# A change to a kernel

A Trainium2 kernel in Tile for eight cores. Each change is traced through the code before it is run; then its result is given, and at the end why.

## The inputs

From the reference program:

~~~python
kernel_name = 'mk_seq_preln_d1_jaxref_r8_f32816'
~~~

The reference program's inputs, by name, type and shape, before any split over the cores:

~~~text
L0_attn_x: bfloat16 [2, 1024, 128]
L0_attn_norm_w: bfloat16 [128]
L0_attn_Wq: bfloat16 [128, 128]
L0_attn_Wk: bfloat16 [128, 128]
L0_attn_Wv: bfloat16 [128, 128]
L0_attn_Wqf: bfloat16 [8, 16]
L0_attn_Wkf: bfloat16 [8, 16]
L0_attn_Wout: bfloat16 [256, 128]
L0_ffn_Wgate: bfloat16 [128, 8]
L0_ffn_bgate: bfloat16 [8]
L0_ffn_W1: bfloat16 [8, 128, 256]
L0_ffn_b1: bfloat16 [8, 256]
L0_ffn_W2: bfloat16 [8, 128, 256]
L0_ffn_b2: bfloat16 [8, 256]
L0_ffn_Wg: bfloat16 [8, 256, 256]
L0_ffn_bg: bfloat16 [8, 256]
L0_ffn_Wl: bfloat16 [8, 256, 256]
L0_ffn_bl: bfloat16 [8, 256]
L0_ffn_W3: bfloat16 [8, 256, 128]
L0_ffn_b3: bfloat16 [8, 128]
~~~

## The kernel

This version passes the check below.

~~~python
import numpy as np
import ml_dtypes
import concourse.bass as bass
import concourse.tile as tile
from concourse import mybir
BF = mybir.dt.bfloat16
F32 = mybir.dt.float32
ALU = mybir.AluOpType
ACT = mybir.ActivationFunctionType
AX = mybir.AxisListType
PSUM = bass.MemoryType.PSUM
GROUP = [list(range(8))]
NEG = -1.0e30
PR = mybir.dt.float32r
QK = mybir.dt.float32r
def input_shard_spec() -> dict[str, tuple]:
    return {}
def _consts():
    p = np.arange(128)
    ident = np.eye(128, dtype=np.float32)
    q = p % 64
    kk = p
    ok = (kk[None, :] >= q[:, None]) & (kk[None, :] <= q[:, None] + 64)
    ok_first = ok & ~((p[:, None] < 64) & (kk[None, :] < 64))
    ms = np.where(ok, 0.0, NEG).astype(np.float32)
    ms_first = np.where(ok_first, 0.0, NEG).astype(np.float32)
    bm16 = (p[:, None] // 8 == np.arange(16)[None, :]).astype(np.float32)
    m4 = ((p[:, None] % 32) // 8 == np.arange(4)[None, :]).astype(np.float32)
    common = np.concatenate([ident, ms, ms.T, bm16, m4], axis=1)
    per = []
    for r in range(8):
        first = r % 4 == 0
        w = np.array([1.0 if (s // 4 == r // 4 and s < r) else 0.0 for s in range(8)], np.float32)
        a = ms_first if first else ms
        per.append(np.concatenate([a, a.T, np.broadcast_to(w, (128, 8))], axis=1))
    bf = ml_dtypes.bfloat16
    return common.astype(bf), np.stack(per).astype(bf)
def kernel(tc: tile.TileContext, ins: dict, outs: list) -> None:
    nc = tc.nc
    full = lambda t: t[tuple([slice(None)] * len(t.shape))]
    out = full(outs[0]).rearrange("b t d -> (b t) d")
    I = {k.replace("L0_attn_", "").replace("L0_ffn_", ""): full(v) for k, v in ins.items()}
    x = I["x"].rearrange("b t d -> (b t) d")
    common_np, per_np = _consts()
    cdram = nc.inline_tensor(common_np, name="cconst")
    pdram = nc.inline_tensor(per_np, name="pconst")
    with (
        tc.sbuf_pool(name="wt", bufs=1) as wp,
        tc.sbuf_pool(name="work", bufs=1) as sp,
        tc.sbuf_pool(name="loop", bufs=3) as lp,
    ):
        warm = wp.tile([128, 512], BF, name="warm")
        nc.vector.memset(warm[:], 0.0)
        pid = nc.sync.partition_id()
        xs = wp.tile([128, 3, 128], BF, name="xs")
        nc.sync.dma_start(out=xs[:, 0:2, :], in_=x[bass.ds(pid * 256, 256), :].rearrange("(c p) d -> p c d", p=128))
        halo = (pid * 4 + 31) % 32
        nc.sync.dma_start(out=xs[0:64, 2, :], in_=x[bass.ds(halo * 64, 64), :])
        wfT = wp.tile([16, 20], BF, name="wfT")
        nc.scalar.dma_start(out=wfT[:, 0:8], in_=I["Wqf"].rearrange("a b -> b a"))
        nc.scalar.dma_start(out=wfT[:, 8:16], in_=I["Wkf"].rearrange("a b -> b a"))
        cst = wp.tile([128, 404], BF, name="cst")
        nc.scalar.dma_start(out=cst[:], in_=cdram[:, :])
        wqkv = wp.tile([128, 3, 128], BF, name="wqkv")
        nc.scalar.dma_start(out=wqkv[:, 0, :], in_=I["Wq"])
        nc.gpsimd.dma_start(out=wqkv[:, 1, :], in_=I["Wk"])
        nc.gpsimd.dma_start(out=wqkv[:, 2, :], in_=I["Wv"])
        nw_b = wp.tile([128, 1], BF, name="nw_b")
        nc.sync.dma_start(out=nw_b[:], in_=I["norm_w"].rearrange("(p o) -> p o", o=1))
        pst = wp.tile([128, 264], BF, name="pst")
        nc.sync.dma_start(out=pst[:], in_=pdram[bass.ds(pid, 1), :, :].rearrange("o p f -> p (o f)"))
        nc.scalar.preload_act_table_set("natural_log_exp_and_others")
        vaug = sp.tile([128, 4, 16, 9], BF, name="vaug")
        nc.gpsimd.memset(vaug[:, :, :, 8:9], 1.0)
        eps5 = wp.tile([128, 1], F32, name="eps5")
        nc.gpsimd.memset(eps5[:], 1e-5)
        ones = wp.tile([128, 128], BF, name="ones")
        nc.gpsimd.memset(ones[:], 1.0)
        eighth = wp.tile([128, 256], BF, name="eighth")
        nc.gpsimd.memset(eighth[:], 0.125)
        epsz = wp.tile([128, 2, 16], F32, name="epsz")
        nc.gpsimd.memset(epsz[:, 0, :], 1e-6)
        nc.gpsimd.memset(epsz[:, 1, :], 0.0)
        cmp_ = sp.tile([128, 2, 64], F32, name="cmp")
        nc.gpsimd.memset(cmp_[:, 1, :], 0.0)
        wout = wp.tile([128, 2, 128], BF, name="wout")
        bias_r = wp.tile([64, 128], BF, name="bias_r")
        b3 = wp.tile([8, 128], BF, name="b3")
        wgate_b = wp.tile([128, 8], BF, name="wgate_b")
        bgate_b = wp.tile([128, 8], BF, name="bgate_b")
        w1 = wp.tile([128, 8, 256], BF, name="w1")
        w2 = wp.tile([128, 8, 256], BF, name="w2")
        wg = wp.tile([128, 8, 2, 256], BF, name="wg")
        wl = wp.tile([128, 8, 2, 256], BF, name="wl")
        w3 = wp.tile([128, 8, 2, 128], BF, name="w3")
        def load_experts(a, b):
            e = slice(a, b)
            return [
                nc.sync.dma_start(out=w2[:, e], in_=I["W2"][e].rearrange("e h f -> h e f")),
                nc.sync.dma_start(out=w1[:, e], in_=I["W1"][e].rearrange("e h f -> h e f")),
                nc.sync.dma_start(out=wg[:, e], in_=I["Wg"][e].rearrange("e (k p) f -> p e k f", p=128)),
                nc.sync.dma_start(out=wl[:, e], in_=I["Wl"][e].rearrange("e (k p) f -> p e k f", p=128)),
                nc.sync.dma_start(out=w3[:, e], in_=I["W3"][e].rearrange("e (k p) f -> p e k f", p=128)),
            ]
        load_experts(0, 2)
        load_experts(2, 4)
        nc.sync.dma_start(out=wout[:], in_=I["Wout"].rearrange("(k p) d -> p k d", p=128))
        nc.sync.dma_start(out=wgate_b[:], in_=I["Wgate"])
        nc.sync.dma_start(out=bgate_b[:], in_=I["bgate"].rearrange("(o e) -> o e", o=1).broadcast_to([128, 8]))
        for n, nm in enumerate(["b1", "b2", "bg", "bl"]):
            nc.sync.dma_start(out=bias_r[16 * n : 16 * n + 16, :], in_=I[nm].rearrange("e (t f) -> (e t) f", f=128))
        nc.sync.dma_start(out=b3[:], in_=I["b3"])
        wdiag = wp.tile([128, 8, 128], F32, name="wdiag")
        wpre = sp.tile([128, 8], F32, name="wpre")
        ident = cst[:, 0:128]
        ms1, mt1 = cst[:, 128:256], cst[:, 256:384]
        bm16, m4b = cst[:, 384:400], cst[:, 400:404]
        ms0, mt0, wpre_b = pst[:, 0:128], pst[:, 128:256], pst[:, 256:264]
        msk = [(ms0, mt0), (ms1, mt1)]
        kT = sp.tile([128, 320], BF, name="kT")
        qT = sp.tile([128, 256], BF, name="qT")
        gT = sp.tile([128, 256], BF, name="gT")
        kTm = sp.tile([128, 4, 320], BF, name="kTm")
        gTm = sp.tile([128, 2, 4, 128], BF, name="gTm")
        qTm = sp.tile([128, 4, 256], QK, name="qTm")
        kTf = sp.tile([128, 320], QK, name="kTf")
        qf = sp.tile([128, 5, 256], BF, name="qf")
        base = sp.tile([128, 2, 128], F32, name="base")
        allst = sp.tile([128, 8, 64], F32, name="allst")
        m4 = wp.tile([128, 4], F32, name="m4")
        identf = wp.tile([128, 128], F32, name="identf")
        kf = sp.tile([128, 2, 6, 16, 8], BF, name="kf")
        tmp_s = sp.tile([128, 2, 7, 4, 9], F32, name="tmp_s")
        ktok = sp.tile([128, 2, 16, 12], BF, name="ktok")
        def spin(dst, n, cols=512):
            for _ in range(n):
                nc.tensor.matmul(dst, warm[:, 0:128], warm[:, 0:cols], start=True, stop=True, skip_group_check=True)
        with tc.tile_pool(name="pp", bufs=1, space=PSUM) as pp:
            for i in range(8):
                if i != 5:
                    pp.tile([128, 512], F32, name=f"pb{i}", tag=f"b{i}")
                else:
                    pw_ = pp.tile([128, 512], F32, name=f"pb{i}", tag=f"b{i}")
            def bank(i, shape, dt=F32):
                return pp.tile(shape, dt, name=f"pb{i}", tag=f"b{i}")
            spin(pw_[:], 9)
            nc.vector.tensor_copy(m4[:], m4b)
            wf_rep = sp.tile([16, 16, 8], BF, name="wf_rep")
            nc.vector.tensor_copy(wf_rep[:], wfT[:, 0:8].unsqueeze(1).broadcast_to([16, 16, 8]))
            nc.vector.tensor_copy(wfT[:, 16:20], wfT[:, 8:12])
            kf_rep = sp.tile([16, 16, 12], BF, name="kf_rep")
            nc.vector.tensor_copy(kf_rep[:], wfT[:, 8:20].unsqueeze(1).broadcast_to([16, 16, 12]))
            nc.gpsimd.tensor_copy(identf[:], ident)
            nw = wp.tile([128, 1], F32, name="nw")
            nc.vector.tensor_copy(nw[:], nw_b[:])
            p = bank(0, [128, 128], BF)
            nc.tensor.transpose(p[:], wqkv[:, 0, :], ident)
            wqT = sp.tile([128, 128], PR, name="wqT")
            nc.scalar.copy(wqT[:], p[:])
            p = bank(1, [128, 192])
            nc.tensor.matmul(p[:], wf_rep[:].rearrange("p a b -> p (a b)"), kf_rep[:].rearrange("p a b -> p (a b)"), start=True, stop=True)
            bd = sp.tile([128, 16, 12], PR, name="bd")
            nc.vector.tensor_tensor(bd[:], p[:].rearrange("p (a b) -> p a b", a=16), bm16.unsqueeze(2).broadcast_to([128, 16, 12]), ALU.mult)
            p = bank(2, [128, 192])
            nc.tensor.matmul(p[:], wqT[:], bd[:].rearrange("p a b -> p (a b)"), start=True, stop=True)
            spin(pw_[:], 4)
            wn = sp.tile([128, 2, 128], PR, name="wn")
            nc.scalar.copy(wn[:], wqkv[:, 0:2, :])
            w12 = sp.tile([128, 320], PR, name="w12")
            nc.gpsimd.tensor_copy(w12[:, 0:192].rearrange("p (a b) -> p a b", a=16)[:, :, 0:8], wqkv[:, 1, :].rearrange("p (a b) -> p a b", a=16))
            nc.gpsimd.tensor_copy(w12[:, 0:192].rearrange("p (a b) -> p a b", a=16)[:, :, 8:12], wqkv[:, 1, :].rearrange("p (a b) -> p a b", a=16)[:, :, 0:4])
            nc.gpsimd.tensor_copy(w12[:, 192:320], wqkv[:, 2, :])
            w6 = sp.tile([128, 5, 16, 8], PR, name="w6")
            pw = p[:].rearrange("p (a b) -> p a b", a=16)
            nc.scalar.copy(w6[:, 0], pw[:, :, 0:8])
            for d in range(1, 5):
                nc.scalar.mul(w6[:, d], pw[:, :, d : d + 8], 0.25 if d == 4 else 0.5)
            st6 = sp.tile([128, 3, 6], F32, name="st6")
            mv = sp.tile([128, 3, 2], F32, name="mv")
            nc.vector.memset(mv[64:128, 2, :], 1.0)
            for c, n in ((0, 128), (1, 128), (2, 64)):
                nc.vector.bn_stats(st6[0:n, c, :], xs[0:n, c, :])
                nc.vector.bn_aggr(mv[0:n, c, :], st6[0:n, c, :])
            rh = sp.tile([128, 3], F32, name="rh")
            nc.vector.tensor_scalar(rh[:], mv[:, :, 1], 1.0 + 1e-6, 1e-11, ALU.mult, ALU.add)
            nc.scalar.activation(rh[:], rh[:], ACT.Ln)
            nc.scalar.activation(rh[:], rh[:], ACT.Exp, scale=-0.5)
            h = sp.tile([128, 3, 128], F32, name="h")
            for c, n in ((0, 128), (1, 128), (2, 64)):
                nc.vector.tensor_scalar(h[0:n, c, :], xs[0:n, c, :], mv[0:n, c, 0:1], rh[0:n, c : c + 1], ALU.subtract, ALU.mult)
            hT = sp.tile([128, 320], PR, name="hT")
            p = bank(4, [128, 320])
            nc.tensor.transpose(p[:, 64:192], h[:, 0, :], identf[:])
            nc.tensor.transpose(p[:, 192:320], h[:, 1, :], identf[:])
            nc.tensor.transpose(p[:, 0:64], h[0:64, 2, :], identf[0:64, 0:64])
            spin(pw_[:], 3)
            nc.vector.tensor_scalar(hT[:], p[:], nw[:], None, ALU.mult)
            ra = sp.tile([128, 2], F32, name="ra")
            nc.scalar.activation(ra[:], mv[:, 0:2, 1], ACT.Ln, bias=eps5[:])
            nc.scalar.activation(ra[:], ra[:], ACT.Exp, scale=-0.5)
            pk = [bank(c, [128, 320]) for c in range(2)]
            for c in range(2):
                nc.tensor.matmul(pk[c][:], hT[:, 64 + 128 * c : 192 + 128 * c], w12[:], start=True, stop=True)
            for c in range(2):
                nc.scalar.copy(ktok[:, c].rearrange("p a b -> p (a b)"), pk[c][:, 0:192])
                nc.scalar.copy(vaug[:, 2 * c + 1, :, 0:8], pk[c][:, 192:320].rearrange("p (a b) -> p a b", a=16))
            pkT = bank(2, [128, 320])
            nc.tensor.matmul(pkT[:], wn[:, 1, :], hT[:], start=True, stop=True)
            pq = bank(6, [128, 256])
            nc.tensor.matmul(pq[:], wn[:, 0, :], hT[:, 64:320], start=True, stop=True)
            pg0 = bank(3, [128, 256])
            nc.tensor.matmul(pg0[:], w6[:, 0].rearrange("p a b -> p (a b)"), hT[:, 64:320], start=True, stop=True)
            nc.vector.tensor_copy(kT[:], pkT[:])
            nc.scalar.copy(qT[:], pq[:])
            nc.scalar.copy(gT[:], pg0[:])
            pv = bank(7, [128, 2, 128])
            for c in range(2):
                nc.tensor.matmul(pv[:, c, :], hT[:, 128 * c : 128 * c + 128], w12[:, 192:320], start=True, stop=True)
            spin(pw_[:], 4)
            m4x = m4[:].unsqueeze(1).unsqueeze(3).broadcast_to([128, 7, 4, 9])
            for c in range(2):
                k0 = ktok[:, c, :, 0:8]
                wrap = bass.AP(k0.tensor, k0.offset, [k0.ap[0], [1, 5], [12, 16], [1, 8]])
                nc.vector.tensor_tensor(kf[:, c, 0:5], k0.unsqueeze(1).broadcast_to([128, 5, 16, 8]), wrap, ALU.mult)
                nc.gpsimd.tensor_copy(kf[:, c, 5], k0)
                pst_ = bank(4 + c, [128, 7, 36])
                for t in (6, 0, 1, 2, 3, 4, 5):
                    for g in range(4):
                        lhs = kf[:, c, t, 4 * g : 4 * g + 4, :].rearrange("p a b -> p (a b)") if t < 6 else ones[:, 32 * g : 32 * g + 32]
                        nc.tensor.matmul(
                            pst_[32 * g : 32 * g + 32, t, :],
                            lhs,
                            vaug[:, 2 * c + 1, 4 * g : 4 * g + 4, :].rearrange("p a b -> p (a b)"),
                            start=True, stop=True, tile_position=(0, 32 * g), skip_group_check=True,
                        )
                if c == 0:
                    for s in range(4):
                        nc.vector.tensor_scalar(kTm[:, s, :], kT[:], m4[:, s : s + 1], None, ALU.mult)
                nc.vector.tensor_tensor(tmp_s[:, c], pst_[:].rearrange("p t (s v) -> p t s v", s=4), m4x, ALU.mult)
            tot = nc.vector.tensor_reduce(cmp_[:, 1, 0:63].rearrange("p (t v) -> p t v", t=7), tmp_s[:].rearrange("p c t s v -> p t v c s"), AX.XY, ALU.add)
            with tc.collective(replica_groups=GROUP, shared_outs=[allst[:]], sems=1) as cc:
                (recv,) = cc.sems
                inc = cc.remote_dma_broadcast_einops(allst[:], cmp_[:, 1, :], remote_sem=recv, repeat="R p f -> S p R f")
                cc.wait_inc(recv, inc, acquire=[allst[:]])
            for c in range(2):
                nc.gpsimd.tensor_tensor(gTm[:, c], gT[:, 128 * c : 128 * c + 128].unsqueeze(1).broadcast_to([128, 4, 128]), m4b.unsqueeze(2).broadcast_to([128, 4, 128]), ALU.mult)
            nc.scalar.copy(kTf[:], pkT[:])
            for s in range(4):
                nc.scalar.mul(qTm[:, s, :], pq[:], m4[:, s : s + 1])
            nc.scalar.activation(qf[:, 0, :], gT[:], ACT.Square, scale=0.5)
            nc.scalar.copy(vaug[:, 0::2, :, 0:8], pv[:].rearrange("p c (a b) -> p c a b", a=16))
            nc.gpsimd.tensor_copy(wpre[:], wpre_b)
            nc.gpsimd.tensor_tensor(wdiag[:], identf[:].unsqueeze(1).broadcast_to([128, 8, 128]), wpre[:].unsqueeze(2).broadcast_to([128, 8, 128]), ALU.mult)
            for c in range(2):
                nc.gpsimd.tensor_scalar(base[:, c, :], xs[:, c, :], mv[:, c, 0:1], ra[:, c : c + 1], ALU.subtract, ALU.mult)
            nc.gpsimd.tensor_tensor(base[:], base[:], xs[:, 0:2, :], ALU.add)
        negm = sp.tile([128, 2, 16], BF, name="negm")
        PT = sp.tile([128, 2, 16, 128], BF, name="PT")
        AT = sp.tile([128, 2, 16, 128], BF, name="AT")
        cat = sp.tile([128, 2, 2, 16, 8], BF, name="cat")
        x1 = sp.tile([128, 2, 128], F32, name="x1")
        y = sp.tile([128, 2, 128], F32, name="y")
        yT = sp.tile([128, 256], F32, name="yT")
        yTb = sp.tile([128, 2, 128], BF, name="yTb")
        pre = sp.tile([128, 63], F32, name="pre")
        mv2 = sp.tile([128, 2, 2], F32, name="mv2")
        st62 = sp.tile([128, 2, 6], F32, name="st62")
        r2 = sp.tile([128, 2], F32, name="r2")
        zz = sp.tile([128, 2, 2, 16], F32, name="zz")
        sx = sp.tile([128, 2, 7, 16, 9], BF, name="sx")
        bmx = bm16.unsqueeze(1).unsqueeze(3).broadcast_to([128, 7, 16, 9])
        wgate = wp.tile([128, 8], F32, name="wgate")
        bias = wp.tile([128, 4, 8, 2], F32, name="bias")
        gl = sp.tile([128, 2, 8], F32, name="gl")
        srt = sp.tile([128, 2, 8], F32, name="srt")
        nmid = sp.tile([128, 2], F32, name="nmid")
        sel = sp.tile([128, 2, 8], F32, name="sel")
        comb = sp.tile([128, 2, 8], F32, name="comb")
        combb = sp.tile([128, 2, 8], BF, name="combb")
        wsum = sp.tile([128, 2], F32, name="wsum")
        combT = sp.tile([8, 256], BF, name="combT")
        with (
            tc.tile_pool(name="pbig", bufs=3, space=PSUM, reuse_waits="tile") as pb,
            tc.tile_pool(name="psm", bufs=2, space=PSUM, reuse_waits="tile") as ps,
        ):
            def scores(c, hf):
                t = pb.tile([128, 2, 512], F32, name="p_s", tag="big")
                for gg in range(2):
                    nc.tensor.matmul(t[:, gg, :].rearrange("p (s k) -> p s k", s=4), ident, msk[c][0].unsqueeze(1).broadcast_to([128, 4, 128]), start=True, stop=False, skip_group_check=True)
                for ii in range(2):
                    i = 2 * c + ii
                    for gg in range(2):
                        r = 32 * (2 * hf + gg)
                        nc.tensor.matmul(
                            t[64 * ii : 64 * ii + 64, gg, :].rearrange("p (s k) -> p s k", s=4),
                            qT[r : r + 32, 64 * i : 64 * i + 64],
                            kTm[r : r + 32, :, 64 * i : 64 * i + 128],
                            start=False, stop=True, tile_position=(r, 64 * ii), skip_group_check=True,
                        )
                nc.vector.tensor_reduce(negm[:, c, 8 * hf : 8 * hf + 8], t[:].rearrange("p g (s k) -> p (g s) k", s=4), AX.X, ALU.max, negate=True)
            def linear(c, hf):
                t = pb.tile([128, 2, 512], F32, name="p_l", tag="big")
                for gg in range(2):
                    r = 32 * (2 * hf + gg)
                    nc.tensor.matmul(
                        t[:, gg, :].rearrange("p (s k) -> p s k", s=4),
                        kT[r : r + 32, 64 + 128 * c : 192 + 128 * c],
                        gTm[r : r + 32, c],
                        start=True, stop=True, tile_position=(r, 0), skip_group_check=True,
                    )
                a = AT[:, c, 8 * hf : 8 * hf + 8, :]
                nc.scalar.activation(a, t[:].rearrange("p g (s k) -> p (g s) k", s=4), ACT.Square, bias=1.0, scale=0.5)
                nc.gpsimd.affine_select(out=a, in_=a, pattern=[[0, 8], [1, 128]], compare_op=ALU.is_ge, fill=0.0, base=0, channel_multiplier=-1)
            def window(c, hf):
                t = pb.tile([128, 2, 512], F32, name="p_t", tag="big")
                for gg in range(2):
                    nc.tensor.matmul(t[:, gg, :].rearrange("p (s k) -> p s k", s=4), ident, msk[c][1].unsqueeze(1).broadcast_to([128, 4, 128]), start=True, stop=False, skip_group_check=True)
                for ii in range(2):
                    i = 2 * c + ii
                    for gg in range(2):
                        r = 32 * (2 * hf + gg)
                        nc.tensor.matmul(
                            t[:, gg, :].rearrange("p (s k) -> p s k", s=4)[:, :, 64 * ii : 64 * ii + 64],
                            kTf[r : r + 32, 64 * i : 64 * i + 128],
                            qTm[r : r + 32, :, 64 * i : 64 * i + 64],
                            start=False, stop=False, tile_position=(r, 0), skip_group_check=True,
                        )
                for gg in range(2):
                    for s in range(4):
                        hd = 8 * hf + 4 * gg + s
                        nc.tensor.matmul(t[:, gg, 128 * s : 128 * s + 128], negm[:, c, hd : hd + 1].broadcast_to([128, 128]), ident, start=False, stop=True, skip_group_check=True)
                return nc.scalar.activation(PT[:, c, 8 * hf : 8 * hf + 8, :], t[:].rearrange("p g (s k) -> p (g s) k", s=4), ACT.Exp, scale=float(1.0 / np.sqrt(8.0)))
            def lin_values(c):
                t = ps.tile([128, 2, 16, 9], F32, name="p_v", tag="sm")
                for hd in range(16):
                    nc.tensor.matmul(t[:, 0, hd, :], AT[:, c, hd, :], vaug[:, 2 * c + 1, hd, :], start=hd == 0, stop=False, skip_group_check=True)
                for k in range(7):
                    lhs = qf[:, k, 128 * c : 128 * c + 128] if k < 5 else (gT if k == 5 else eighth)[:, 128 * c : 128 * c + 128]
                    nc.tensor.matmul(t[:, 0].rearrange("p a b -> p (a b)"), lhs, sx[:, c, k].rearrange("p a b -> p (a b)"), start=False, stop=k == 6, skip_group_check=True)
                return t
            def win_values(t, c, hf):
                for hd in range(8 * hf, 8 * hf + 8):
                    for ii in range(2):
                        nc.tensor.matmul(t[64 * ii : 64 * ii + 64, 1, hd, :], PT[:, c, hd, 64 * ii : 64 * ii + 64], vaug[:, 2 * c + ii, hd, :], start=False, stop=True, tile_position=(0, 64 * ii), skip_group_check=True)
            def finish(t, c):
                nc.vector.tensor_tensor(zz[:, c], t[:, :, :, 8], epsz[:], ALU.add)
                nc.vector.reciprocal(zz[:, c], zz[:, c])
                nc.vector.tensor_tensor(cat[:, c].rearrange("p l a b -> p (l a) b"), t[:, :, :, 0:8].rearrange("p l a b -> p (l a) b"), zz[:, c].rearrange("p l a -> p (l a)").unsqueeze(2).broadcast_to([128, 32, 8]), ALU.mult)
            def prefix():
                pp_ = ps.tile([128, 64], F32, name="p_pre", tag="sm")
                for r in range(8):
                    pt = nc.tensor.matmul(pp_[:], wdiag[:, r, :], allst[:, r, :], start=r == 0, stop=r == 7)
                nc.vector.tensor_tensor(sx[:, 0], pp_[:, 0:63].rearrange("p (t v) -> p t v", t=7).unsqueeze(2).broadcast_to([128, 7, 16, 9]), bmx, ALU.mult)
                own = nc.vector.tensor_reduce(cmp_[:, 0, 0:63].rearrange("p (t v) -> p t v", t=7), tmp_s[:, 0].rearrange("p t s v -> p t v s"), AX.X, ALU.add)
                tc.add_manual_dep(own.ins, tot.ins.name, mybir.DependencyInfo(mybir.DependencyClass.NoSync, mybir.DependencyReason.SCHED_ONLY), reason="off the exchange path")
                nc.vector.tensor_tensor(pre[:], pp_[:, 0:63], cmp_[:, 0, 0:63], ALU.add)
                nc.gpsimd.tensor_tensor(sx[:, 1], pre[:].rearrange("p (t v) -> p t v", t=7).unsqueeze(2).broadcast_to([128, 7, 16, 9]), bmx, ALU.mult)
                for d in load_experts(4, 6) + load_experts(6, 8):
                    tc.add_manual_dep(d.ins, pt.ins.name, mybir.DependencyInfo(mybir.DependencyClass.Sync, mybir.DependencyReason.DATA), reason="after the state exchange")
            def project(c):
                pc = ps.tile([128, 2, 128], BF, name="p_cT", tag="sm")
                for k in range(2):
                    nc.tensor.transpose(pc[:, k, :], cat[:, c, k].rearrange("p a b -> p (a b)"), ident)
                catT = lp.tile([128, 2, 128], BF, name="catT")
                nc.vector.tensor_copy(catT[:], pc[:])
                po = ps.tile([128, 512], F32, name="p_o", tag="sm")
                spin(po[:], 2 if c else 0)
                for k in range(2):
                    nc.tensor.matmul(po[:, 0:128], catT[:, k, :], wout[:, k, :], start=k == 0, stop=k == 1)
                nc.vector.tensor_tensor(x1[:, c, :], po[:, 0:128], base[:, c, :], ALU.add)
                nc.vector.bn_stats(st62[:, c, :], x1[:, c, :])
                nc.vector.bn_aggr(mv2[:, c, :], st62[:, c, :])
                nc.scalar.activation(r2[:, c : c + 1], mv2[:, c, 1:2], ACT.Ln, bias=eps5[:])
                last = nc.scalar.activation(r2[:, c : c + 1], r2[:, c : c + 1], ACT.Exp, scale=-0.5)
                nc.vector.tensor_scalar(y[:, c, :], x1[:, c, :], mv2[:, c, 0:1], r2[:, c : c + 1], ALU.subtract, ALU.mult)
                return last
            def normed(c):
                p = ps.tile([128, 512], F32, name="p_yT", tag="sm")
                spin(p[:], 5 if c else 0)
                nc.tensor.transpose(p[:, 0:128], y[:, c, :], identf[:])
                nc.scalar.copy(yTb[:, :, 64 * c : 64 * c + 64], p[:, 0:128].rearrange("p (h t) -> p t h", t=2))
                p = ps.tile([128, 128], F32, name="p_yT2", tag="sm")
                nc.tensor.transpose(p[:], y[:, c, :], identf[:])
                nc.vector.tensor_copy(yT[:, 128 * c : 128 * c + 128], p[:])
            def gate(c):
                p = ps.tile([128, 8], F32, name="p_gate", tag="sm")
                nc.tensor.matmul(p[:], yT[:, 128 * c : 128 * c + 128], wgate[:], start=True, stop=True)
                nc.vector.tensor_tensor(gl[:, c, :], p[:], bgate_b[:], ALU.add)
                nc.vector.max(srt[:, c, :], gl[:, c, :])
                nc.vector.tensor_scalar(nmid[:, c : c + 1], srt[:, c, 0:1], -1.0, None, ALU.mult)
                ex = nc.scalar.activation(comb[:, c, :], gl[:, c, :], ACT.Exp, bias=nmid[:, c : c + 1], scale=1.0)
                nc.vector.scalar_tensor_tensor(sel[:, c, :], gl[:, c, :], srt[:, c, 1:2], comb[:, c, :], ALU.is_ge, ALU.mult, accum_out=wsum[:, c : c + 1])
                nc.vector.reciprocal(wsum[:, c : c + 1], wsum[:, c : c + 1])
                nc.vector.tensor_scalar(combb[:, c, :], sel[:, c, :], wsum[:, c : c + 1], None, ALU.mult)
                return ex
            def query_features():
                for a in range(2):
                    pr = ps.tile([128, 2, 256], F32, name="p_r", tag="sm")
                    for b in range(2):
                        nc.tensor.matmul(pr[:, b, :], w6[:, 1 + 2 * a + b].rearrange("p a b -> p (a b)"), hT[:, 64:320], start=True, stop=True)
                    nc.vector.tensor_tensor(qf[:, 1 + 2 * a : 3 + 2 * a, :], pr[:], gT[:].unsqueeze(1).broadcast_to([128, 2, 256]), ALU.mult)
            nc.gpsimd.tensor_copy(wgate[:], wgate_b[:])
            scores(0, 0)
            linear(0, 0)
            scores(0, 1)
            linear(0, 1)
            window(0, 0)
            query_features()
            window(0, 1)
            prefix()
            scores(1, 0)
            t0 = lin_values(0)
            win_values(t0, 0, 0)
            linear(1, 0)
            win_values(t0, 0, 1)
            finish(t0, 0)
            scores(1, 1)
            linear(1, 1)
            project(0)
            window(1, 0)
            t1 = lin_values(1)
            win_values(t1, 1, 0)
            window(1, 1)
            p = ps.tile([128, 64], BF, name="p_bias", tag="sm")
            nc.tensor.transpose(p[:], bias_r[:], ident[0:64, 0:64])
            nc.vector.tensor_copy(bias[:].rearrange("p a b c -> p (a b c)"), p[:])
            normed(0)
            gate(0)
            win_values(t1, 1, 1)
            finish(t1, 1)
            project(1)
            normed(1)
            last_exp = gate(1)
            tbl = nc.scalar.preload_act_table_set("silu_and_others")
            tc.add_manual_dep(tbl.ins, last_exp.ins.name, mybir.DependencyInfo(mybir.DependencyClass.NoSync, mybir.DependencyReason.SCHED_ONLY), reason="table after exp")
        fin = sp.tile([128, 256], BF, name="fin")
        cbc = sp.tile([128, 8, 256], BF, name="cbc")
        with (
            tc.tile_pool(name="pf", bufs=4, space=PSUM, reuse_waits="tile") as pf,
            tc.tile_pool(name="pg", bufs=3, space=PSUM, reuse_waits="tile") as pg,
            tc.tile_pool(name="py", bufs=1, space=PSUM, reuse_waits="tile") as py,
        ):
            pacc = py.tile([128, 2, 128], F32, name="p_acc", tag="y")
            def up(e):
                p2 = pf.tile([128, 2, 256], F32, name="p_x2", tag="x")
                p1 = pf.tile([128, 2, 256], F32, name="p_x1", tag="x")
                for t in range(2):
                    nc.tensor.matmul(p2[:, t, :], w2[:, e, 128 * t : 128 * t + 128], yTb[:].rearrange("p a b -> p (a b)"), start=True, stop=True)
                for t in range(2):
                    nc.tensor.matmul(p1[:, t, :], w1[:, e, 128 * t : 128 * t + 128], yTb[:].rearrange("p a b -> p (a b)"), start=True, stop=True)
                t2 = lp.tile([128, 2, 256], BF, name="t2")
                z = lp.tile([128, 2, 256], BF, name="z")
                for t in range(2):
                    nc.scalar.activation(t2[:, t, :], p2[:, t, :], ACT.Identity, bias=bias[:, 1, e, t : t + 1])
                    nc.vector.scalar_tensor_tensor(z[:, t, :], p1[:, t, :], bias[:, 0, e, t : t + 1], t2[:, t, :], ALU.add, ALU.mult)
                return z
            def combine_weights():
                p = pg.tile([8, 2, 128], BF, name="p_cbT", tag="g")
                for c in range(2):
                    nc.tensor.transpose(p[:, c, :], combb[:, c, :], ident)
                nc.vector.tensor_copy(combT[:].rearrange("p (t m) -> p t m", t=2), p[:].rearrange("p c (h t) -> p t (c h)", t=2))
                for c in range(2):
                    nc.tensor.matmul(pacc[:, c, :], combT[:, 128 * c : 128 * c + 128], b3[:], start=c == 0, stop=False, skip_group_check=True)
                for c in range(2):
                    for t in range(2):
                        nc.tensor.matmul(pacc[64 * c : 64 * c + 64, t, :], identf[:].rearrange("p (h t) -> p t h", t=2)[:, t, :], x1[:, c, :], start=False, stop=False, tile_position=(0, 64 * c), skip_group_check=True)
            def spread(k):
                p = pg.tile([128, 2, 2, 128], F32, name="p_cb", tag="g")
                for j in range(2):
                    for c in range(2):
                        nc.tensor.matmul(p[:, j, c, :], combb[:, c, 2 * k + j : 2 * k + j + 1].broadcast_to([128, 128]), ident, start=True, stop=True, skip_group_check=True)
                nc.scalar.copy(cbc[:, 2 * k : 2 * k + 2, :].rearrange("p k (t m) -> p k t m", t=2), p[:].rearrange("p k c (h t) -> p k t (c h)", t=2))
            z = up(0)
            combine_weights()
            spread(0)
            for e in range(8):
                zn = up(e + 1) if e < 7 else None
                p3 = pg.tile([128, 2, 256], F32, name="p_g", tag="g")
                p4 = pg.tile([128, 2, 256], F32, name="p_l", tag="g")
                for t in range(2):
                    for k in range(2):
                        nc.tensor.matmul(p3[:, t, :], wg[:, e, k, 128 * t : 128 * t + 128], z[:, k, :], start=k == 0, stop=k == 1)
                for t in range(2):
                    for k in range(2):
                        nc.tensor.matmul(p4[:, t, :], wl[:, e, k, 128 * t : 128 * t + 128], z[:, k, :], start=k == 0, stop=k == 1)
                s = lp.tile([128, 2, 256], BF, name="s")
                sc = lp.tile([128, 2, 256], BF, name="sc")
                o = lp.tile([128, 2, 256], BF, name="o")
                for t in range(2):
                    nc.scalar.activation(s[:, t, :], p3[:, t, :], ACT.Silu, bias=bias[:, 2, e, t : t + 1])
                    nc.gpsimd.tensor_tensor(sc[:, t, :], s[:, t, :], cbc[:, e, :], ALU.mult)
                    nc.vector.scalar_tensor_tensor(o[:, t, :], p4[:, t, :], bias[:, 3, e, t : t + 1], sc[:, t, :], ALU.add, ALU.mult)
                if e < 3:
                    spread(e + 1)
                for c in range(2):
                    for k in range(2):
                        nc.tensor.matmul(pacc[:, c, :], o[:, k, 128 * c : 128 * c + 128], w3[:, e, k, :], start=False, stop=e == 7 and k == 1, skip_group_check=True)
                z = zn
            nc.vector.tensor_copy(fin[:], pacc[:].rearrange("p a b -> p (a b)"))
        every = sp.tile([128, 8, 256], BF, name="every")
        with tc.collective(replica_groups=GROUP, shared_outs=[every[:]], sems=1) as cc:
            (recv,) = cc.sems
            inc = cc.remote_dma_broadcast_einops(every[:], fin[:], remote_sem=recv, repeat="R p f -> S p R f")
            cc.wait_inc(recv, inc, acquire=[every[:]])
        nc.sync.dma_start(out=out.rearrange("(r p c) d -> p r (c d)", p=128, c=2), in_=every[:])
~~~

## The check

Each version is built for the chip and then run in the instruction-level simulator with its race detector on. The run must end, and the outputs must be finite and agree with the reference within bounds. A version can fail by a data race, a semaphore race, a deadlock, NaN or inf, wrong values, a read of memory that it has not written, or a refusal by the build. The simulator fills memory that was never written with NaN and refuses most reads of bytes that still belong to an earlier tile. Tile gives a tile its slot at its first write; tiles of one tag take their slots in the order in which the code first writes them, while other ready work may be reordered; a deadlock over slots is found when the kernel is built. The race detector takes semaphore waits and drains, with what follows from them, as order. Queue order serves between TensorE's matmuls and transposes, except in the row-tile case below; on another engine it does not order a compute instruction's write after an earlier compute instruction's read, whatever the distance. It also counts as data races, when nothing orders them, two engines on one PSUM bank and 32-partition quadrant, reads included; two matmuls from different row tiles of one tiling mode into one bank and quadrant; and two Pool instructions in which different Q7 cores both read or both write the same 16 partitions, the cores being counted from each operand's start partition. A wait on an engine's compute instruction covers its earlier compute instructions. Most reads of SBUF or PSUM bytes last written under another tensor's name are refused, padding included.

## Change 1, to the kernel above

~~~diff
--- before.py
+++ after.py
@@ -78,11 +78,8 @@
         nc.gpsimd.memset(ones[:], 1.0)
         eighth = wp.tile([128, 256], BF, name="eighth")
         nc.gpsimd.memset(eighth[:], 0.125)
-        epsz = wp.tile([128, 2, 16], F32, name="epsz")
-        nc.gpsimd.memset(epsz[:, 0, :], 1e-6)
-        nc.gpsimd.memset(epsz[:, 1, :], 0.0)
-        cmp_ = sp.tile([128, 2, 64], F32, name="cmp")
-        nc.gpsimd.memset(cmp_[:, 1, :], 0.0)
+        cmp_ = sp.tile([128, 2, 64], PR, name="cmp")
+        nc.gpsimd.memset(cmp_[:, 1, :].bitcast(F32), 0.0)
         wout = wp.tile([128, 2, 128], BF, name="wout")
         bias_r = wp.tile([64, 128], BF, name="bias_r")
         b3 = wp.tile([8, 128], BF, name="b3")
@@ -110,7 +107,7 @@
         for n, nm in enumerate(["b1", "b2", "bg", "bl"]):
             nc.sync.dma_start(out=bias_r[16 * n : 16 * n + 16, :], in_=I[nm].rearrange("e (t f) -> (e t) f", f=128))
         nc.sync.dma_start(out=b3[:], in_=I["b3"])
-        wdiag = wp.tile([128, 8, 128], F32, name="wdiag")
+        wdiag = wp.tile([128, 8, 128], PR, name="wdiag")
         wpre = sp.tile([128, 8], F32, name="wpre")
         ident = cst[:, 0:128]
         ms1, mt1 = cst[:, 128:256], cst[:, 256:384]
@@ -126,7 +123,7 @@
         kTf = sp.tile([128, 320], QK, name="kTf")
         qf = sp.tile([128, 5, 256], BF, name="qf")
         base = sp.tile([128, 2, 128], F32, name="base")
-        allst = sp.tile([128, 8, 64], F32, name="allst")
+        allst = sp.tile([128, 8, 64], PR, name="allst")
         m4 = wp.tile([128, 4], F32, name="m4")
         identf = wp.tile([128, 128], F32, name="identf")
         kf = sp.tile([128, 2, 6, 16, 8], BF, name="kf")
@@ -298,16 +295,18 @@
                             start=False, stop=True, tile_position=(r, 64 * ii), skip_group_check=True,
                         )
                 nc.vector.tensor_reduce(negm[:, c, 8 * hf : 8 * hf + 8], t[:].rearrange("p g (s k) -> p (g s) k", s=4), AX.X, ALU.max, negate=True)
-            def linear(c, hf):
+            def linear(c, hf, after=None):
                 t = pb.tile([128, 2, 512], F32, name="p_l", tag="big")
                 for gg in range(2):
                     r = 32 * (2 * hf + gg)
-                    nc.tensor.matmul(
+                    mm = nc.tensor.matmul(
                         t[:, gg, :].rearrange("p (s k) -> p s k", s=4),
                         kT[r : r + 32, 64 + 128 * c : 192 + 128 * c],
                         gTm[r : r + 32, c],
                         start=True, stop=True, tile_position=(r, 0), skip_group_check=True,
                     )
+                    if after is not None:
+                        tc.add_manual_dep(mm.ins, after.ins.name, mybir.DependencyInfo(mybir.DependencyClass.NoSync, mybir.DependencyReason.SCHED_ONLY), reason="prefix first")
                 a = AT[:, c, 8 * hf : 8 * hf + 8, :]
                 nc.scalar.activation(a, t[:].rearrange("p g (s k) -> p (g s) k", s=4), ACT.Square, bias=1.0, scale=0.5)
                 nc.gpsimd.affine_select(out=a, in_=a, pattern=[[0, 8], [1, 128]], compare_op=ALU.is_ge, fill=0.0, base=0, channel_multiplier=-1)
@@ -342,10 +341,14 @@
                 for hd in range(8 * hf, 8 * hf + 8):
                     for ii in range(2):
                         nc.tensor.matmul(t[64 * ii : 64 * ii + 64, 1, hd, :], PT[:, c, hd, 64 * ii : 64 * ii + 64], vaug[:, 2 * c + ii, hd, :], start=False, stop=True, tile_position=(0, 64 * ii), skip_group_check=True)
-            def finish(t, c):
-                nc.vector.tensor_tensor(zz[:, c], t[:, :, :, 8], epsz[:], ALU.add)
-                nc.vector.reciprocal(zz[:, c], zz[:, c])
-                nc.vector.tensor_tensor(cat[:, c].rearrange("p l a b -> p (l a) b"), t[:, :, :, 0:8].rearrange("p l a b -> p (l a) b"), zz[:, c].rearrange("p l a -> p (l a)").unsqueeze(2).broadcast_to([128, 32, 8]), ALU.mult)
+            def finish(t, c, halves):
+                for half in halves:
+                    den = t[:, half, :, 8]
+                    if half == 0:
+                        nc.vector.tensor_scalar(zz[:, c, 0], den, 1e-6, None, ALU.add)
+                        den = zz[:, c, 0]
+                    nc.vector.reciprocal(zz[:, c, half], den)
+                    nc.vector.tensor_tensor(cat[:, c, half], t[:, half, :, 0:8], zz[:, c, half].unsqueeze(2).broadcast_to([128, 16, 8]), ALU.mult)
             def prefix():
                 pp_ = ps.tile([128, 64], F32, name="p_pre", tag="sm")
                 for r in range(8):
@@ -357,6 +360,7 @@
                 nc.gpsimd.tensor_tensor(sx[:, 1], pre[:].rearrange("p (t v) -> p t v", t=7).unsqueeze(2).broadcast_to([128, 7, 16, 9]), bmx, ALU.mult)
                 for d in load_experts(4, 6) + load_experts(6, 8):
                     tc.add_manual_dep(d.ins, pt.ins.name, mybir.DependencyInfo(mybir.DependencyClass.Sync, mybir.DependencyReason.DATA), reason="after the state exchange")
+                return pt
             def project(c):
                 pc = ps.tile([128, 2, 128], BF, name="p_cT", tag="sm")
                 for k in range(2):
@@ -364,7 +368,6 @@
                 catT = lp.tile([128, 2, 128], BF, name="catT")
                 nc.vector.tensor_copy(catT[:], pc[:])
                 po = ps.tile([128, 512], F32, name="p_o", tag="sm")
-                spin(po[:], 2 if c else 0)
                 for k in range(2):
                     nc.tensor.matmul(po[:, 0:128], catT[:, k, :], wout[:, k, :], start=k == 0, stop=k == 1)
                 nc.vector.tensor_tensor(x1[:, c, :], po[:, 0:128], base[:, c, :], ALU.add)
@@ -407,18 +410,19 @@
             window(0, 0)
             query_features()
             window(0, 1)
-            prefix()
+            pfx = prefix()
             scores(1, 0)
             t0 = lin_values(0)
             win_values(t0, 0, 0)
-            linear(1, 0)
+            linear(1, 0, pfx)
             win_values(t0, 0, 1)
-            finish(t0, 0)
+            finish(t0, 0, (0, 1))
             scores(1, 1)
             linear(1, 1)
             project(0)
             window(1, 0)
             t1 = lin_values(1)
+            finish(t1, 1, (0,))
             win_values(t1, 1, 0)
             window(1, 1)
             p = ps.tile([128, 64], BF, name="p_bias", tag="sm")
@@ -427,7 +431,7 @@
             normed(0)
             gate(0)
             win_values(t1, 1, 1)
-            finish(t1, 1)
+            finish(t1, 1, (1,))
             project(1)
             normed(1)
             last_exp = gate(1)
~~~

### Trace

1. The hunks in order.
 - Setup: `epsz` and its two Pool memsets go. `cmp_` becomes float32r (`PR`), and its plane 1 is zeroed through `.bitcast(F32)`.
 - `wdiag` [128,8,128] becomes `PR`.
 - `allst` [128,8,64] becomes `PR`; it is the landing buffer of the first broadcast.
 - `linear` gains `after`, a NoSync edge on both of its matmuls (tag `big`).
 - `finish` takes `halves` and works per plane of `t` (tag `sm`).
 - `prefix` returns `pt`.
 - `project` loses `spin(po[:], 2 if c else 0)`.
 - Call sequence: `linear(1, 0, pfx)`, `finish(t0, 0, (0, 1))`, and `finish(t1, 1, (0,))` before `win_values(t1, 1, 0)`, with `finish(t1, 1, (1,))` at the end.

2. Is `epsz` still read anywhere? Its only reader was the first line of the old `finish`, which is replaced. No wait was written by hand for those memsets. SBUF use falls by 128 bytes per partition, and the three retyped tiles keep 4-byte elements. Closed.

3. Who writes every byte of `cmp_` before it is read? Plane 1, columns 0 to 62, comes from `tot`, whose output is `cmp_[:, 1, 0:63]`. Column 63 comes from the memset of all 64 columns. The bitcast is between two 4-byte types on the same tile, so bytes and owner are unchanged. Plane 0, columns 0 to 62, comes from `own`; column 63 is unwritten, but the only reader, `pre`, takes `cmp_[:, 0, 0:63]`. No NaN enters here.

4. Is a float32r output legal for these instructions? On Vector, `bd` is already a `PR` output of a `tensor_tensor`, and `hT` one of a `tensor_scalar`. The new form is `tensor_reduce` with add into `PR`. Could the builder count this as low-precision accumulation? The element is 4 bytes and VectorE computes in fp32; the printed lines do not show the builder's test for float32r. It remains a build risk without a line that decides it. On Pool, `wdiag` is written by `tensor_tensor` as `PR`, while `w12` is a Pool `tensor_copy` into `PR`; both operands are SBUF.

5. Is the remote broadcast into float32r legal? `cc.remote_dma_broadcast_einops(allst[:], cmp_[:, 1, :], ...)` now has `PR` on both sides. The Trainium skill's DMA page says that a float32r source is read as float32, so a float32r destination always casts, and that casting requires a DMA issued from GpSimd. The line names no issuing queue, and that page's table is about ordinary DMAs. If the helper uses Pool or moves raw bytes, this is allowed; if it goes through an HWDGE cast check, the build refuses. No printed line shows which, so this is a second open build risk, not an established fault. The transfer shape, `recv` and `inc` are unchanged, and `acquire=[allst[:]]` still covers the reader.

6. Prefix matmul: `nc.tensor.matmul(pp_[:], wdiag[:, r, :], allst[:, r, :], start=r == 0, stop=r == 7)`. Both operands are `PR`, as in the existing pair `wqT` and `bd`, so the types are not mixed. The moving size is 64 and the stationary size 128. For r=0 the bank's bits are cleared, r=1..7 accumulate, and the output is 64 fp32 = 256 bytes in one bank. All 64 columns of `allst` land from 64 defined columns, column 63 being zero.

7. Values: `wdiag` holds only 0 and 1, so its rounding is exact. The state rounds to float32r, but the consumers `sx[:, 0]` and `sx[:, 1]` are bf16, which is coarser than the types used in the projections. No amplification follows from this change beyond that bf16 rounding. Wrong values are not indicated.

8. `linear(1, 0, pfx)`: does the new edge close a cycle? The direction follows `tc.add_manual_dep(own.ins, tot.ins.name, ...)`, where `own` is later, so `mm` follows `pt`. `pt` needs `wdiag`, `allst` and an `sm` slot. The `sm` first writes run p_r, p_r, p_pre, t0: p_pre waits for the first p_r to be read by the Vector multiply into `qf`. None of this needs the third tile from `linear` in `big` or AT of c=1. The collective needs `cmp_`, produced before this section. In `big`, `scores(1,0)` is written before `linear(1,0)` and `scores(1,1)` after it; p_pre waits for neither of the latter. Both instructions are on TensorE, where the queue carries the order. No cycle.

9. `finish` per half, operands. For half 0, `tensor_scalar(zz[:, c, 0], den, 1e-6, None, ALU.add)` reads one PSUM stream [128,16] at step 9 and writes SBUF. The reciprocal is in place on `zz`. For half 1 the reciprocal reads `t[:, 1, :, 8]` directly. The final multiply has one PSUM input [128,16,8] and one SBUF broadcast [128,16,8], and `cat[:, c, half]` has the same shape. The old constants were 1e-6 for plane 0 and 0.0 for plane 1, so the arithmetic agrees. The window denominator is positive for the same reason as before: the sum of exponentials after subtraction of the row maximum. The dependent Vector steps are tracked reads and writes of tiles, so waits are generated.

10. The early `finish(t1, 1, (0,))` is the sensitive move. `t1` is 2·16·9·4 = 1152 bytes, one bank. `lin_values(1)` ends with k=6 on plane 0; Vector then reads plane 0 while `win_values(t1, 1, 0)` wants to write plane 1, hd 0..7, of the same bank. Can TensorE write and VectorE read collide? Within one tile, same-bank accesses of two engines are serialized by bank, not bytes, so the matmuls wait for the Vector reads. The last trip, hd=15 of `win_values(t1, 1, 1)`, also comes after them, and `finish(t1, 1, (1,))` follows it. No conflict.

11. Do plane 1's written bits survive? `start=hd == 0` in `lin_values` clears the bank over all four quadrants. Plane 1's columns 144..287 stay clear until the first window matmul overwrites them. Vector reads do not touch the bits, as the Trainium skill's PSUM page states that only TensorE changes them. The two `ii` halves use partitions 0-63 and 64-127, distinct quadrants. Every element is written before the half-1 read. Closed.

12. Slots around `t1`: after it come p_bias, p_yT, p_yT2 and p_gate, sharing the other `sm` slot in turn. `t1` is released after `finish(t1, 1, (1,))`, the same final reader position as before. `win_values(t1,1,0)` now waits for Vector, whose half-0 work waits only on `lin_values(1)` and needs no later slot. No deadlock. `cat[:, 1, 0]` is written early, `cat[:, 1, 1]` late, and `project(1)` transposes both after.

13. Removed spin: `po[:, 0:128]` is started by k=0 and read at 0:128 only. Columns 128 to 511 are never read, so nothing unwritten appears.

14. Weighing: races, slots, bits and values all close. The riskiest new access is the same-bank Vector read before the window matmuls, closed by bank-level ordering within `t1`. What remains is the build's treatment of float32r in the remote DMA and in `tensor_reduce` with add, undecided by the printed lines. The forecast is a pass, with refusal by the build the main alternative.

Verdict before the run: it passes the check (chance of passing: 70 in 100).

### Result

The version was refused by the build.

~~~text
ValueError: Not accumulating in float32! This might be a precision bug. Fix or silence `with nc.allow_low_precision(reason=...):`
~~~

## Trying a fix

Step 4's build risk is the fault: "Not accumulating in float32!" fits `tot`, the `ALU.add` reduction into `cmp_` retyped `PR`; `own` has the same slip. The sums need F32 output or `nc.allow_low_precision`. An F32 exchange and a later rounding copy keep the `PR` prefix matmul and avoid step 5's cast.

~~~diff
--- before.py
+++ after.py
@@ -79,6 +79,6 @@
         eighth = wp.tile([128, 256], BF, name="eighth")
         nc.gpsimd.memset(eighth[:], 0.125)
-        cmp_ = sp.tile([128, 2, 64], PR, name="cmp")
-        nc.gpsimd.memset(cmp_[:, 1, :].bitcast(F32), 0.0)
+        cmp_ = sp.tile([128, 2, 64], F32, name="cmp")
+        nc.gpsimd.memset(cmp_[:, 1, :], 0.0)
         wout = wp.tile([128, 2, 128], BF, name="wout")
         bias_r = wp.tile([64, 128], BF, name="bias_r")
@@ -124,5 +124,6 @@
         qf = sp.tile([128, 5, 256], BF, name="qf")
         base = sp.tile([128, 2, 128], F32, name="base")
-        allst = sp.tile([128, 8, 64], PR, name="allst")
+        allst = sp.tile([128, 8, 64], F32, name="allst")
+        allr = sp.tile([128, 8, 64], PR, name="allr")
         m4 = wp.tile([128, 4], F32, name="m4")
         identf = wp.tile([128, 128], F32, name="identf")
@@ -351,7 +352,8 @@
                     nc.vector.tensor_tensor(cat[:, c, half], t[:, half, :, 0:8], zz[:, c, half].unsqueeze(2).broadcast_to([128, 16, 8]), ALU.mult)
             def prefix():
+                nc.vector.tensor_copy(allr[:], allst[:])
                 pp_ = ps.tile([128, 64], F32, name="p_pre", tag="sm")
                 for r in range(8):
-                    pt = nc.tensor.matmul(pp_[:], wdiag[:, r, :], allst[:, r, :], start=r == 0, stop=r == 7)
+                    pt = nc.tensor.matmul(pp_[:], wdiag[:, r, :], allr[:, r, :], start=r == 0, stop=r == 7)
                 nc.vector.tensor_tensor(sx[:, 0], pp_[:, 0:63].rearrange("p (t v) -> p t v", t=7).unsqueeze(2).broadcast_to([128, 7, 16, 9]), bmx, ALU.mult)
                 own = nc.vector.tensor_reduce(cmp_[:, 0, 0:63].rearrange("p (t v) -> p t v", t=7), tmp_s[:, 0].rearrange("p t s v -> p t v s"), AX.X, ALU.add)
~~~

Both reductions write F32 again, and the exchange is F32 on both sides. The Vector copy waits for the acquired `allst` and fills all 512 columns of `allr`, so both prefix operands are `PR`. It costs 2048 bytes per partition. Left over are a second build refusal or an effect of the reordered `finish`; both look less likely than a pass. Chance of passing: 85 in 100.

The patched version passed the check.

The run confirms that the check accepts F32 reductions with a rounding copy into `allr`; the patched version was not run on a chip. The patch cures the fault for the check. It gives up the retyping of `cmp_` and `allst` and adds a Vector copy between exchange and prefix. The need for an F32 exchange is unproven; rounding `cmp_[:, 1, :]` into a `PR` tile before sending is another place.

## Why change 1 failed

The deciding rule is the builder's own, and the message shows it: a `tensor_reduce` with add must have the dtype float32 as its output, unless `nc.allow_low_precision` silences the check. Float32r has four bytes but is another dtype. In the first kernel the lines of both sums stood as they do after the change, and the `F32` of their output tile protected them. The message names no line; the sum over both chunks is likely the one refused, being traced first.

On a chip. The build refuses this version, so no program exists and nothing reaches a chip.

The trace in hindsight. Step 4 found the right instruction but left the question open. It asked, "Could the builder count this as low-precision accumulation?", and weighed against that the element size and the engine's fp32 arithmetic; step 14 still forecast a pass. The builder judges the declared dtype. The printed code offered no precedent: its float32r outputs `bd` and `hT` are a multiply and a scale, `wqT` and `w12` are copies, and no reduction of the first kernel writes float32r.

These two versions do not decide step 5's cast worry: the failing version was refused, likely at `tot`, which is traced before the exchange, and the patched version exchanges float32 on both sides. Step 9's window denominator stands: `PT` holds exponentials and column 8 of `vaug` is 1.0, as in the first kernel. Step 3's statement about `cmp_` bytes and step 10's bank ordering stand.

To carry over. When a tile is retyped from float32 to float32r, list every add reduction that writes it: four bytes per element do not make it float32 for the builder's accumulation check. Let each such sum write float32 and round it in a separate copy where a matmul needs float32r, unless the lower precision is meant and `nc.allow_low_precision` says so.
